# A change to a kernel

A Trainium2 kernel in raw Bass. Each change is traced through the code before it is run; then its result is given, and at the end why.

## The inputs

From the reference program:

~~~python
kernel_name = 'mk_vit_tower_d1_tok_img1024_r4_512eac'
~~~

The reference program's inputs, by name, type and shape:

~~~text
x: float32 [64, 3, 96, 96]
L0_tok_W: float32 [256, 768]
L0_tok_b: float32 [256]
L0_tok_cls_token: float32 [1, 1, 256]
L0_tok_pos_enc: float32 [1, 37, 256]
L0_attn_wq: float32 [256, 256]
L0_attn_wk: float32 [256, 256]
L0_attn_wv: float32 [256, 256]
L0_attn_wo: float32 [256, 256]
L0_attn_w1: float32 [256, 704]
L0_attn_w2: float32 [704, 256]
L0_attn_w3: float32 [256, 704]
L0_attn_ln1_g: float32 [256]
L0_attn_ln1_b: float32 [256]
L0_attn_ln2_g: float32 [256]
L0_attn_ln2_b: float32 [256]
L0_ffn_gate_wi: float32 [256, 1024]
L0_ffn_gate_bi: float32 [1024]
L0_ffn_gate_wo: float32 [1024, 256]
L0_ffn_gate_bo: float32 [256]
L0_ffn_exp_wi: float32 [8, 256, 1024]
L0_ffn_exp_bi: float32 [8, 1024]
L0_ffn_exp_wo: float32 [8, 1024, 256]
L0_ffn_exp_bo: float32 [8, 256]
~~~

## The kernel

This version passes the check below. Parts that the changes do not touch are left out, as marked.

~~~python
from contextlib import ExitStack
import concourse.bass as bass
from concourse import mybir
import numpy as np
F32 = mybir.dt.float32
BF16 = mybir.dt.bfloat16
U32 = mybir.dt.uint32
ALU = mybir.AluOpType
ACT = mybir.ActivationFunctionType
AX = mybir.AxisListType
P = 128
IMAGES, CH, SIDE, PATCH = 64, 3, 96, 16
GRID = SIDE // PATCH
SEQ = GRID * GRID + 1
D = 256
DM = D // P
HEADS, HD = 16, 16
HIDDEN = 704
GLU = [min(P, HIDDEN - P * i) for i in range((HIDDEN + P - 1) // P)]
EXPERTS, FF = 8, 1024
FT = FF // P
PK = CH * PATCH * PATCH // P
GROUPS = 4
GI = IMAGES // GROUPS
GT = GI * SEQ
HALF = GT // 2
TILES = [(a, min(P, GT - a)) for a in range(0, GT, P)]
NT = len(TILES)
BATCHES = (range(0, 3), range(3, NT))
PAIRS = GI // 2
PITCH = 64
TOKENS = IMAGES * SEQ
SLOTS = 64
EBUFS = 4
CHUNKS = TOKENS // SLOTS
ROW = D + EXPERTS
LAMBDA, ALPHA = 1.0507009873554805, 1.6732632423543772
LA = LAMBDA * ALPHA
EPS = 1e-5
NEG = -1.0e30
STORES = 2
PRIMED = 16
C_ID, C_TRI, C_MASK = 0, P, 2 * P
C_COS = C_MASK + 8 * SEQ
C_SIN = C_COS + NT * HD
C_IOTA = C_SIN + NT * HD
C_TOK = C_IOTA + NT * EXPERTS
C_HEAD = C_TOK + NT
C_PAR = C_HEAD + 4
C_PAD = C_PAR + 2
C_LNLA = C_PAD + SLOTS
C_ALL = C_LNLA + 1
def constants():
# ... lines 54 to 57 left out
    key = np.tile(np.arange(SEQ), 8)
# ... lines 59 to 75 left out
DENSE = [0, 1, 2, 3]
SCORE = [4, 6]
PATCH_STEPS = range(0, CH)
EMBED_STEPS = (4, 7)
# ... lines 80 to 94 left out
def each_tile(kind):
    return [(kind, t) for t in range(NT)]
def back_jobs(front):
    def halves(turned, kinds, per):
        return [j for n in range(2) for j in [(turned, t) for t in BATCHES[n]] + [(k, n * per + f) for f in range(per) for k in kinds]]
    return (
        list(attention_steps(front)) + each_tile("wo") + [("embed", i) for i in range(len(EMBED_STEPS), 2 * DM)] * front
        + halves("a2", ("glu", "up"), len(GLU)) + each_tile("w2") + each_tile("token") * front + halves("y", ("gate",), FT) + each_tile("logit")
        + (each_tile("a1") + each_tile("qk") + [("v", i) for i in range(PAIRS // 2)]) * front + [("pos", 0)] + each_tile("qkT") * front
    )
FIRST_JOBS = (
    [("patch", i) for i in range(2 * PK)] + [("embed", i) for i in range(2 * DM)] + each_tile("token") + each_tile("a1") + each_tile("qk")
    + [("v", i) for i in range(PAIRS // 2)] + each_tile("qkT")
)
def expert_steps():
    yield from (("xT", 0), ("xT", 1), ("mid", 0))
    for e in range(EXPERTS):
        if e + 2 < EXPERTS:
            yield ("xT", e + 2)
        if e + 1 < EXPERTS:
            yield ("mid", e + 1)
        yield ("down", e)
        if e:
            yield ("back", e - 1)
    yield ("back", EXPERTS - 1)
SETUP_JOBS = [("wt", i) for i in range(PK)] + [("small", 0), ("posT", 0)]
class Banks:
    def __init__(self):
        self.uses = [0] * 8
        self.jobs = {}
        self.turn = 0
        self.scores = 0
        self.section("setup", SETUP_JOBS, 1)
        self.section("first", FIRST_JOBS, 1)
        self.section("loop", back_jobs(True), GROUPS - 1)
        self.section("last", back_jobs(False), 1)
        self.section("count", [("all", 0)], 1)
        self.section("expert", list(expert_steps()), 0)
# ... lines 133 to 146 left out
        for job, (bank, before) in placed.items():
            self.jobs[(name,) + job] = (bank, base[bank] + before, count[bank])
        self.uses = [u + times * c for u, c in zip(base, count)]
    def bank(self, name, *job):
        return self.jobs[(name,) + job][0]
    def vacant(self, name, *job, g=0):
        bank, before, per = self.jobs[(name,) + job]
        return g * per + before
    def filled(self, name, *job, g=0):
        return self.vacant(name, *job, g=g) + 1
    emptied = filled
def build(nc, x, tok_W, tok_b, cls_token, pos_enc, wq, wk, wv, wo, w1, w2, w3, ln1_g, ln1_b, ln2_g, ln2_b,
# ... lines 159 to 161 left out
    with ctx:
        def sb(name, shape, dt=F32):
            return ctx.enter_context(nc.sbuf_tensor(name, shape, dt))
        def sem(name):
            return ctx.enter_context(nc.semaphore(name))
        rows = nc.dram_tensor("token_rows", [TOKENS + SLOTS, ROW], F32, kind="Internal").ap()
        lists = nc.dram_tensor("expert_lists", [EXPERTS * TOKENS, 1], U32, kind="Internal").ap()
        con = sb("con", [P, C_ALL])
        ident = con[:, C_ID:C_ID + P]
# ... lines 171 to 173 left out
        ones = sb("ones", [P, P])
        small_rows = sb("small_rows", [P, P])
        small = sb("small", [P, P])
        WT = sb("WT", [P, PK, D])
# ... lines 178 to 185 left out
        gwi_s = gate_area[:, 0:DM * FF].rearrange("p (k n) -> p k n", k=DM)
        gwo_s = gate_area[:, DM * FF:].rearrange("p (f n) -> p f n", f=FT)
        gbo_s = sb("gbo_s", [P, D])
        S_TB, S_CLS, S_G1, S_B1, S_G2, S_B2 = 0, 2, 4, 6, 8, 10
        S_GB = 12
        S_EB = S_GB + FT
        S_EO = S_EB + EXPERTS * FT
        S_ROWS = S_EO + EXPERTS * DM
        gate_exp_bias = sb("gate_exp_bias", [P, FT])
        gate_lin_bias = sb("gate_lin_bias", [P, FT])
        XC = PATCH * SIDE
        EW = DM * FF
        VN, KN = PAIRS * D, 2 * DM * 4 * 2 * SEQ
        arena = sb("arena", [P, 2 * XC + VN + KN])
        xin = arena[:, 0:2 * XC].rearrange("p (c n) -> p c n", c=2)
        V = arena[:, 2 * XC:2 * XC + VN].rearrange("p (i n) -> p i n", i=PAIRS)
# ... lines 202 to 225 left out
        probsT = sb("probsT", [P, 2, 2, 4 * P])
# ... lines 227 to 232 left out
        th = sb("th", [P, 4, HALF])
# ... lines 234 to 256 left out
        ewi = [a[:, 0:EW].rearrange("p (k n) -> p k n", k=DM) for a in expert_areas]
        ewo = [a[:, EW:2 * EW].rearrange("p (f n) -> p f n", f=FT) for a in expert_areas]
        most = sb("most", [P, 1])
        flag_u = sb("flag_u", [P, 1], U32)
        slot_tok = sb("slot_tok", [SLOTS, EXPERTS], U32)
        pad_row = sb("pad_row", [P, SLOTS], U32)
        zero_rows = sb("zero_rows", [SLOTS, ROW])
        xg = probs[:].rearrange("p a h n -> p (a h n)")[0:SLOTS, 0:EXPERTS * ROW].rearrange("p (b n) -> p b n", b=EXPERTS)
        turned = swapped[:].rearrange("p a n -> p (a n)")
        xT, dT = (turned[:, i * 2 * DM * SLOTS:(i + 1) * 2 * DM * SLOTS].rearrange("p (b m n) -> p b m n", b=2, m=DM) for i in range(2))
        ye = turned[0:SLOTS, 4 * DM * SLOTS:4 * DM * SLOTS + 2 * D].rearrange("p (b n) -> p b n", b=2)
        pre, ee, el = (qk[:, i, :].rearrange("p (f n) -> p f n", f=FT) for i in range(3))
        ehT = qk[:, 3:5, :].rearrange("p b (f n) -> p b f n", f=FT)
        ps = ctx.enter_context(nc.psum_tensor("ps", [P, 8, 512], F32))
        full = [sem(f"bank_filled{b}") for b in range(8)]
        free = [sem(f"bank_emptied{b}") for b in range(8)]
        waits_passed = sem("waits_passed")
# ... lines 274 to 276 left out
        small_in = sem("small_in")
# ... lines 278 to 303 left out
        row_out = sem("row_stored")
        list_out = sem("list_stored")
        flag_ready = sem("flag_ready")
        slots_in = sem("slots_in")
        gathered = [sem(f"rows_gathered{e}") for e in range(EXPERTS)]
        ew_in = [sem(f"expert_weights_in{b}") for b in range(EBUFS)]
        pre_ready = sem("expert_pre_ready")
        act_ready = sem("expert_act_ready")
        added = [sem(f"expert_rows_added{e}") for e in range(EXPERTS)]
        def bank(*job):
            return ps[:, banks.bank(*job), :]
        def turns_of(job, g):
            return g if job[0] in ("loop", "expert") else 0
        def full_of(eng, *job, g=0):
            eng.wait_ge(full[banks.bank(*job)], banks.filled(*job, g=turns_of(job, g)))
        def read_of(eng, *job, g=0):
            eng.wait_ge(free[banks.bank(*job)], banks.emptied(*job, g=turns_of(job, g)))
        def all_read(eng, S, kind, indices, g=0):
            last = {banks.bank(S, kind, i): i for i in indices}
            alone(eng)
            for i in last.values():
                read_of(eng, S, kind, i, g=g)
        def vacant_for(eng, *job, g=0):
            eng.wait_ge(free[banks.bank(*job)], banks.vacant(*job, g=turns_of(job, g)))
        def alone(eng):
            eng.sem_inc(waits_passed, 1)
        def filled(ins, *job):
            ins.then_inc(full[banks.bank(*job)], 1)
        def emptied(ins, *job):
            ins.then_inc(free[banks.bank(*job)], 1)
        def expert_passes(eng, body):
            body(0)
            eng.wait_ge(flag_ready, 1)
            more = eng.value_load(flag_u[0:1, 0:1], min_val=0, max_val=1)
            with eng.If(more > 0):
                with eng.Fori(1, CHUNKS) as c:
                    body(c)
        E = "expert"
        LAST = GROUPS - 1
        x_rows = x.rearrange("b c (n r) w -> c b n (r w)", r=PATCH)
        block = ctx.enter_context(nc.Block())
        def store(eng, dst, src, g, done):
            whole = NT - 1
            a, n = TILES[whole]
            eng.dma_start(dst[bass.ds(g * GT, whole * P), :].rearrange("(t p) d -> p t d", p=P), src[:, 0:whole, :]).then_inc(done, 16)
            eng.dma_start(dst[bass.ds(g * GT + a, n), :], src[0:n, whole, :]).then_inc(done, 16)
        @block.sync
        def _(sp):
# ... lines 352 to 357 left out
            pos_nat = h0[0:SEQ, 0, :]
            sp.dma_start(pos_nat, pos_enc[0]).then_inc(small_in, 16)
            for at, v in ((S_TB, tok_b), (S_G1, ln1_g), (S_B1, ln1_b), (S_G2, ln2_g), (S_B2, ln2_b), (S_GB, gate_bi)):
                n = v.shape[0] // P
                sp.dma_start(small_rows[at:at + n, :], v.rearrange("(n p) -> n p", p=P)).then_inc(small_in, 16)
            sp.dma_start(small_rows[S_CLS:S_CLS + DM, :], cls_token[0, 0, :].rearrange("(n p) -> n p", p=P)).then_inc(small_in, 16)
            sp.dma_start(small_rows[S_EB:S_EB + EXPERTS * FT, :], exp_bi.rearrange("e (n p) -> (e n) p", p=P)).then_inc(small_in, 16)
            sp.dma_start(small_rows[S_EO:S_EO + EXPERTS * DM, :], exp_bo.rearrange("e (n p) -> (e n) p", p=P)).then_inc(small_in, 16)
            sp.dma_start(wqk_s[:, :, 0:D], wq.rearrange("(k p) n -> p k n", p=P)).then_inc(weight_in, 16)
            sp.dma_start(wqk_s[:, :, D:2 * D], wk.rearrange("(k p) n -> p k n", p=P)).then_inc(weight_in, 16)
            sp.dma_start(wv_s[:], wv.rearrange("(k p) n -> p k n", p=P)).then_inc(weight_in, 16)
            sp.dma_start(wo_s[:], wo.rearrange("(k p) n -> p k n", p=P)).then_inc(weight_in, 16)
            sp.dma_start(w1_s, w1.rearrange("(k p) n -> p k n", p=P)).then_inc(weight_in, 16)
            sp.dma_start(w3_s, w3.rearrange("(k p) n -> p k n", p=P)).then_inc(weight_in, 16)
# ... lines 372 to 375 left out
            sp.dma_start(gwo_s, gate_wo.rearrange("(k p) n -> p k n", p=P)).then_inc(weight_in, 16)
            sp.dma_start(gbo_s[:], gate_bo.rearrange("(a n) -> a n", a=1).to_broadcast([P, D])).then_inc(weight_in, 16)
            sp.wait_ge(const_ready, 3)
            sp.dma_start(rows[TOKENS:TOKENS + SLOTS, :], zero_rows[:]).then_inc(row_out, 16)
            def load_patches(g, more):
                sp.wait_ge(xp_ready, g * CH + 1)
                alone(sp)
                sp.dma_start(xin[0:GI * GRID, 0, :], x_rows[2, bass.ds(g * GI, GI)]).then_inc(x_in[2], 16)
                if more:
                    sp.wait_ge(xp_ready, g * CH + 2)
                    alone(sp)
                    sp.dma_start(xin[0:GI * GRID, 1, :], x_rows[1, bass.ds((g + 1) * GI, GI)]).then_inc(x_in[1], 16)
                    sp.wait_ge(xp_ready, g * CH + 3)
                    alone(sp)
                    sp.dma_start(xin[0:GI * GRID, 0, :], x_rows[0, bass.ds((g + 1) * GI, GI)]).then_inc(x_in[0], 16)
            def store_group(g):
                for t in range(NT):
                    read_of(sp, "loop", "w2", t, g=g)
                    alone(sp)
                store(sp, out, H2, g, h2_out)
                sp.wait_ge(weights_ready, g + 1)
                alone(sp)
                store(sp, rows, y, g, row_out)
# ... lines 399 to 402 left out
            load_patches(LAST, False)
            store_group(LAST - 1)
            def load_expert(e):
                sp.dma_start(ewi[e % EBUFS], exp_wi[e].rearrange("(k p) n -> p k n", p=P)).then_inc(ew_in[e % EBUFS], 16)
                sp.dma_start(ewo[e % EBUFS], exp_wo[e].rearrange("(f p) n -> p f n", p=P)).then_inc(ew_in[e % EBUFS], 16)
            full_of(sp, "last", "out", 2 * PAIRS - 1)
            load_expert(0)
            full_of(sp, "last", "w2", NT - 1)
            load_expert(1)
            full_of(sp, "last", "logit", NT - 1)
            load_expert(2)
            load_expert(3)
            sp.wait_ge(list_out, PRIMED + 16 * 2 * NT * (GROUPS + 1))
            def body(c):
                if not isinstance(c, int):
                    for e in range(EBUFS):
                        full_of(sp, E, "down", e + EBUFS, g=c - 1)
                        alone(sp)
                        load_expert(e)
                    for e in range(EXPERTS):
                        sp.wait_ge(added[e], PRIMED + 16 * c)
                        alone(sp)
                sp.dma_start(slot_tok[:], lists.rearrange("(e t) o -> t e o", e=EXPERTS)[bass.ds(c * SLOTS, SLOTS), :, 0],
                             allow_slow_non_contiguous=True).then_inc(slots_in, 16)
                for e in range(EBUFS, EXPERTS):
                    full_of(sp, E, "down", e - EBUFS, g=c)
                    alone(sp)
                    load_expert(e)
# ... lines 431 to 434 left out
        def _(pe):
            def turn_tiles(S, job, src, g, f, tiles=range(NT)):
                for t in tiles:
                    a, n = TILES[t]
                    vacant_for(pe, S, job, t, g=g)
                    ready = {"a1": z1_ready, "a2": z2_ready, "y": y_ready}[job]
                    pe.wait_ge(ready, f * NT + t + 1)
                    for m in range(DM):
                        mm = pe.transpose(bank(S, job, t)[:, m * P:m * P + n], src[0:n, t, m * P:(m + 1) * P], ident[0:n, 0:n])
                    filled(mm, S, job, t)
            pe.wait_ge(con_in, 16)
            pe.wait_ge(tokw_in, 16)
            wnat = patT.rearrange("p k n -> p (k n)")[:, 0:DM * PK * P].rearrange("p (m f) -> p m f", m=DM)
            for k in range(PK):
                vacant_for(pe, "setup", "wt", k)
                for m in range(DM):
                    mm = pe.transpose(bank("setup", "wt", k)[:, m * P:(m + 1) * P], wnat[:, m, k * P:(k + 1) * P], ident)
                filled(mm, "setup", "wt", k)
            pe.wait_ge(small_in, 16 * 10)
            vacant_for(pe, "setup", "small", 0)
            filled(pe.transpose(bank("setup", "small", 0)[:, 0:S_ROWS], small_rows[0:S_ROWS, :], ident[0:S_ROWS, 0:S_ROWS]), "setup", "small", 0)
            vacant_for(pe, "setup", "posT", 0)
            for m in range(DM):
                mm = pe.transpose(bank("setup", "posT", 0)[:, m * SEQ:(m + 1) * SEQ], h0[0:SEQ, 0, m * P:(m + 1) * P], ident[0:SEQ, 0:SEQ])
            filled(mm, "setup", "posT", 0)
            pe.wait_ge(setup_done, 2)
            def patch(S, g, f, i):
                k, side = i // 2, i % 2
                c, upper = k // 2, k % 2
                if i % 4 == 0:
                    pe.wait_ge(xp_ready, f * CH + c + 1)
                vacant_for(pe, S, "patch", i, g=g)
                for j in range(3):
                    mm = pe.transpose(bank(S, "patch", i)[:, j * GI * GRID:(j + 1) * GI * GRID], xp[0:GI * GRID, upper, 3 * side + j, :],
                                      ident[0:GI * GRID, 0:GI * GRID])
                filled(mm, S, "patch", i)
            def embed(S, g, i):
                n, m = i // DM, i % DM
                vacant_for(pe, S, "embed", i, g=g)
                if i == 0:
                    all_read(pe, S, "patch", range(2 * PK), g)
                for k in range(PK):
                    mm = pe.matmul(bank(S, "embed", i)[:, 0:HALF], WT[:, k, m * P:(m + 1) * P], patT[:, k, n * HALF:(n + 1) * HALF],
                                   start=(k == 0), stop=(k == PK - 1))
                filled(mm, S, "embed", i)
            def tokens(S, g):
                for t, (a, n) in enumerate(TILES):
                    vacant_for(pe, S, "token", t, g=g)
                    if t in (0, 2):
                        all_read(pe, S, "embed", range(2 * DM if t else DM), g)
                    for m in range(DM):
                        mm = pe.transpose(bank(S, "token", t)[0:n, m * P:(m + 1) * P], h0T[:, m, a:a + n], ident)
                    filled(mm, S, "token", t)
# ... lines 488 to 505 left out
            def turn_queries(S, g, f):
                for t, (a, n) in enumerate(TILES):
                    vacant_for(pe, S, "qkT", t, g=g)
                    pe.wait_ge(qk_ready, f * NT + t + 1)
                    for m in range(2 * DM):
                        mm = pe.transpose(bank(S, "qkT", t)[:, m * P:m * P + n], qk[0:n, t, m * P:(m + 1) * P], ident[0:n, 0:n])
                    filled(mm, S, "qkT", t)
                all_read(pe, S, "qkT", range(NT), g)
            def position(S, g):
                vacant_for(pe, S, "pos", 0, g=g)
                pe.wait_ge(sel_ready, g + 1)
                before = bank(S, "pos", 0)[:, 0:NT * EXPERTS].rearrange("p (t e) -> p t e", e=EXPERTS)
                pe.matmul(before, tri, sel[:], start=True, stop=False, skip_group_check=True)
                for back in range(1, NT):
                    pe.matmul(before[:, back:NT, :], ones[:], sel[:, 0:NT - back, :], start=False, stop=False, skip_group_check=True)
                filled(pe.matmul(before, ones[:], selcum[:].rearrange("p (a e) -> p a e", a=1).to_broadcast([P, NT, EXPERTS]),
                                 start=False, stop=True, skip_group_check=True), S, "pos", 0)
            def back(S, g, front):
                for kind, i in attention_steps(front):
                    if kind == "patch":
# ... lines 526 to 605 left out
                for t, (a, n) in enumerate(TILES):
                    vacant_for(pe, S, "logit", t, g=g)
                    if t in (0, 2):
                        pe.wait_ge(hid_ready, g * 2 * FT + (FT if t == 0 else 2 * FT))
                    for f in range(FT):
                        mm = pe.matmul(bank(S, "logit", t)[0:n, 0:D], hidT[:, f, a:a + n], gwo_s[:, f, :], start=(f == 0), stop=(f == FT - 1))
# ... lines 612 to 630 left out
            def body(c):
                for kind, e in expert_steps():
                    vacant_for(pe, E, kind, e, g=c)
                    to = bank(E, kind, e)
                    if kind == "xT":
                        pe.wait_ge(gathered[e], 16 * (c + 1))
                        alone(pe)
                        for m in range(DM):
                            mm = pe.transpose(to[:, m * SLOTS:(m + 1) * SLOTS], xg[:, e, m * P:(m + 1) * P], ident[0:SLOTS, 0:SLOTS])
                    elif kind == "mid":
                        pe.wait_ge(ew_in[e % EBUFS], 32 * (c * (EXPERTS // EBUFS) + e // EBUFS + 1))
                        alone(pe)
                        read_of(pe, E, "xT", e, g=c)
                        for f in range(FT):
                            for k in range(DM):
                                mm = pe.matmul(to[:, f * SLOTS:(f + 1) * SLOTS], ewi[e % EBUFS][:, k, f * P:(f + 1) * P], xT[:, e % 2, k, :],
                                               start=(k == 0), stop=(k == DM - 1))
                    elif kind == "down":
                        pe.wait_ge(act_ready, c * EXPERTS + e + 1)
                        for m in range(DM):
                            for f in range(FT):
                                mm = pe.matmul(to[:, m * SLOTS:(m + 1) * SLOTS], ewo[e % EBUFS][:, f, m * P:(m + 1) * P], ehT[:, e % 2, f, :],
                                               start=(f == 0), stop=(f == FT - 1))
                    else:
                        read_of(pe, E, "down", e, g=c)
                        alone(pe)
                        for m in range(DM):
                            mm = pe.transpose(to[0:SLOTS, m * P:(m + 1) * P], dT[:, e % 2, m, :], ident)
                    filled(mm, E, kind, e)
            expert_passes(pe, body)
        @block.scalar
        def _(act):
            def turned(S, job, dst, g, scale=None, bias=None, tiles=range(NT)):
                for t in tiles:
                    a, n = TILES[t]
                    full_of(act, S, job, t, g=g)
                    if scale is None:
                        last = act.activation(dst[:, :, a:a + n], bank(S, job, t)[:, 0:DM * P].rearrange("p (m n) -> p m n", m=DM)[:, :, 0:n], ACT.Copy)
                    else:
                        for m in range(DM):
                            last = act.activation(dst[:, m, a:a + n], bank(S, job, t)[:, m * P:m * P + n], ACT.Identity,
                                                  scale=small[:, scale + m:scale + m + 1], bias=small[:, bias + m:bias + m + 1])
                    emptied(last, S, job, t)
# ... lines 674 to 676 left out
            def pixels(S, g, f, c):
                act.wait_ge(x_in[c], 16 * (f + 1))
                if c:
                    full_of(act, S, "patch", 4 * c - 1, g=g)
                for upper in range(2):
                    last = act.activation(xp[0:GI * GRID, upper, :, :].rearrange("p w (r x) -> p r w x", x=PATCH),
                                          xin[0:GI * GRID, c % 2, upper * 8 * SIDE:(upper + 1) * 8 * SIDE].rearrange("p (r w x) -> p r w x", w=GRID, x=PATCH),
                                          ACT.Copy)
                last.then_inc(xp_ready, 1)
            def patch(S, g, i):
                k, side = i // 2, i % 2
                full_of(act, S, "patch", i, g=g)
                dst = patT[:, k, :].rearrange("p (b s) -> p b s", s=SEQ)[:, :, 1:SEQ].rearrange("p b (n w) -> p b n w", w=GRID)
                src = bank(S, "patch", i)[:, 0:3 * GI * GRID].rearrange("p (w b n) -> p w b n", w=3, b=GI)
                for j in range(3):
                    last = act.activation(dst[:, :, :, 3 * side + j], src[:, j, :, :], ACT.Copy)
                emptied(last, S, "patch", i)
            def tokens(S, g):
                for t, (a, n) in enumerate(TILES):
                    full_of(act, S, "token", t, g=g)
                    if S == "loop":
                        read_of(act, S, "w2", t, g=g)
                    emptied(act.activation(h0[0:n, t, :], bank(S, "token", t)[0:n, 0:D], ACT.Copy), S, "token", t)
            def project(S, g):
                turned(S, "a1", a1T, g, S_G1, S_B1)
                for i in range(PAIRS // 2):
                    full_of(act, S, "v", i, g=g)
                    emptied(act.activation(V[:, 2 * i:2 * i + 2, :].rearrange("p a n -> p (a n)"), bank(S, "v", i), ACT.Copy), S, "v", i)
                for t, (a, n) in enumerate(TILES):
                    full_of(act, S, "qkT", t, g=g)
                    src = bank(S, "qkT", t).rearrange("p (m n) -> p m n", m=2 * DM)
                    act.activation(kT[:, :, a:a + n], src[:, DM:2 * DM, 0:n], ACT.Copy).then_inc(kT_ready, 1)
                    emptied(act.activation(qT[:, :, a:a + n], src[:, 0:DM, 0:n], ACT.Copy, scale=float(HD) ** -0.5), S, "qkT", t)
            def back(S, g, front):
                if front:
                    pixels(S, g, g + 1, 0)
                for s in range(PAIRS + 3):
# ... lines 714 to 729 left out
                    if s >= 3:
# ... lines 731 to 736 left out
                        src = ps[:, b:b + 2, 0:2 * 2 * SEQ].rearrange("p j (m e c) -> p m j e c", m=DM, e=2)
                        act.activation(even[:, i % 2, :, :].rearrange("p m (j c) -> p m j c", j=2), src[:, :, :, 0, :], ACT.Copy, scale=con[:, C_PAR:C_PAR + 1]).then_inc(even_ready, 1)
                for i in range(2 * len(GLU)):
                    f = i % len(GLU)
# ... lines 741 to 743 left out
                    if i >= 4:
                        read_of(act, S, "up", i - 4, g=g)
                    act.activation(th[0:GLU[f], i % 4, :], bank(S, "glu", i)[0:GLU[f], 0:HALF], ACT.Tanh, scale=0.5).then_inc(th_ready, 1)
                if front:
                    tokens(S, g)
                for i in range(2 * FT):
# ... lines 750 to 756 left out
                    act.activation(lin[:, i % 3, :], bank(S, "gate", i)[:, 0:HALF], ACT.Relu, scale=LAMBDA,
                                   bias=gate_lin_bias[:, f:f + 1]).then_inc(free[banks.bank(S, "gate", i)], 1)
                if front:
                    project(S, g)
# ... lines 761 to 775 left out
            def body(c):
                for kind, e in expert_steps():
                    if kind == "xT":
                        full_of(act, E, "xT", e, g=c)
                        emptied(act.activation(xT[:, e % 2, :, :].rearrange("p m n -> p (m n)"), bank(E, "xT", e)[:, 0:DM * SLOTS], ACT.Copy), E, "xT", e)
                    elif kind == "mid":
                        read_of(act, E, "mid", e, g=c)
                        act.activation(ee, pre, ACT.Exp, bias=con[:, C_LNLA:C_LNLA + 1])
                        act.activation(el, pre, ACT.Relu, scale=LAMBDA).then_inc(pre_ready, 1)
            expert_passes(act, body)
        @block.gpsimd
        def _(pool):
            pool.memset(ones[:], 1.0).then_inc(const_ready, 1)
            pool.memset(zero_rows[:], 0.0).then_inc(const_ready, 1)
            pool.memset(probs[:], 0.0)
# ... lines 791 to 801 left out
            pool.dma_start(lists.rearrange("(q c s) o -> q c (s o)", s=SLOTS, c=4),
                           pad_row[0:quarter, :].rearrange("q (a s) -> q a s", a=1).to_broadcast([quarter, 4, SLOTS])).then_inc(list_out, 16)
            pad = SLOTS // EXPERTS
            for b in range(EXPERTS):
                pool.dma_start(out[TOKENS + b * pad:TOKENS + (b + 1) * pad, :], zero_rows[0:pad, 0:D]).then_inc(added[b], 16)
            def inverse_deviation(which, g):
                for b, tiles in enumerate(BATCHES):
                    done = (g * 4 + which) * 2 + b + 1
                    own = slice(tiles[0], tiles[-1] + 1)
                    pool.wait_ge(var_ready, done)
                    alone(pool)
                    pool.tensor_scalar(var_eps[:, own], mv[:, own, 1], EPS, None, ALU.add).then_inc(pool_step, 1)
                    pool.wait_ge(pool_step, done)
                    pool.tensor_tensor(rstd[:, own], var_eps[:, own], minus_half[:, own], ALU.pow).then_inc(rstd_ready, 1)
            def project(S, g, f):
                for t in range(NT):
                    read_of(pool, S, "a1", t, g=g)
                alone(pool)
                pool.tensor_copy(a1P.rearrange("p m (i n) -> p m i n", n=PITCH)[:, :, :, 0:SEQ],
                                 a1T[:].rearrange("p m (i n) -> p m i n", n=SEQ)).then_inc(a1P_ready, 1)
                for t, (a, n) in enumerate(TILES):
                    read_of(pool, S, "qk", t, g=g)
                    pool.tensor_tensor(qk[0:n, t, :], qk[0:n, t, :], swapped[0:n, t % 2, :], ALU.add).then_inc(qk_ready, 1)
            def spread_keys(S, g, i):
                last_tile = min(NT - 1, ((i + 1) * 2 * SEQ - 1) // P)
                pool.wait_ge(kT_ready, g * NT + last_tile + 1)
                if i >= 2:
                    full_of(pool, S, "score", i - 2, g=g)
                for m in range(DM):
                    last = pool.tensor_tensor(
                        kx[:, i % 2, m, :, :],
                        kT[:, m:m + 1, i * 2 * SEQ:(i + 1) * 2 * SEQ].to_broadcast([P, 4, 2 * SEQ]),
                        con[:, C_HEAD:C_HEAD + 4].rearrange("p (h a) -> p h a", a=1).to_broadcast([P, 4, 2 * SEQ]), ALU.mult)
                last.then_inc(kx_ready, 1)
            def list_tile(t):
                n = TILES[t][1]
                for k in range(2):
                    pool.indirect_dma_start(out=lists, out_offset=bass.IndirectOffsetOnAxis(ap=dest[0:n, k, t:t + 1], axis=0),
                                            in_=tok[0:n, t:t + 1], in_offset=None, bounds_check=EXPERTS * TOKENS - 1,
                                            oob_is_err=False).then_inc(list_out, 16)
            def back(S, g, front):
                spread_keys(S, g, 0)
                for s in range(PAIRS):
# ... lines 845 to 847 left out
                    pool.tensor_tensor(probs[:, s % 3, :, 0:SEQ], probs[:, s % 3, :, 0:SEQ],
                                       share[:, s % 2, :].rearrange("p (h a) -> p h a", a=1).to_broadcast([P, 16, SEQ]),
                                       ALU.mult).then_inc(probs_ready, 1)
                    if s == 2:
                        pool.wait_ge(dest_ready, g + 1)
# ... lines 853 to 857 left out
                for t, (a, n) in enumerate(TILES):
                    read_of(pool, S, "wo", t, g=g)
                    pool.tensor_tensor(res[0:n, t, :], h0[0:n, t, :], h1[0:n, t, :], ALU.add).then_inc(res_ready, 1)
                inverse_deviation(3, g)
                if front:
# ... lines 863 to 876 left out
            def body(c):
                pool.wait_ge(slots_in, 16 * (c + 1))
                alone(pool)
                for e in range(EXPERTS):
                    pool.indirect_dma_start(out=xg[:, e, :], out_offset=None, in_=rows,
                                            in_offset=bass.IndirectOffsetOnAxis(ap=slot_tok[:, e:e + 1], axis=0)).then_inc(gathered[e], 16)
                for e in range(EXPERTS):
                    read_of(pool, E, "back", e, g=c)
                    if e:
                        pool.wait_ge(added[e - 1], PRIMED + 16 * (c + 1))
                    alone(pool)
                    pool.indirect_dma_start(out=out, out_offset=bass.IndirectOffsetOnAxis(ap=slot_tok[:, e:e + 1], axis=0),
                                            in_=ye[:, e % 2, :], in_offset=None, compute_op=ALU.add).then_inc(added[e], 16)
                pool.wait_ge(added[EXPERTS - 1], PRIMED + 16 * (c + 1))
            expert_passes(pool, body)
        @block.vector
        def _(dve):
            class Chain:
                def __init__(self, before):
                    self.before, self.n = before, 0
                def step(self, ins):
                    ins.then_inc(a_step, 1)
                    self.n += 1
                def wait(self):
                    dve.wait_ge(a_step, self.before + self.n)
            FIRST_STEPS, LOOP_STEPS = 5, 39
            def norm(which, dst, src, chain, ready, g, product=None):
                def statistics(t):
                    n = TILES[t][1]
                    return dve.bn_stats(stats[0:n, t, :], src[0:n, t, :])
# ... lines 907 to 945 left out
            dve.tensor_copy(tokf[:], con[:, C_TOK:C_TOK + NT])
            dve.tensor_copy(pad_row[:], con[:, C_PAD:C_PAD + SLOTS]).then_inc(const_ready, 1)
            full_of(dve, "setup", "small", 0)
            dve.tensor_copy(small[:, 0:S_ROWS], bank("setup", "small", 0)[:, 0:S_ROWS]).then_inc(free[banks.bank("setup", "small", 0)], 1)
            read_of(dve, "setup", "small", 0)
            dve.tensor_scalar(gate_exp_bias[:], small[:, S_GB:S_GB + FT], con[:, C_LNLA:C_LNLA + 1], None, ALU.add)
# ... lines 952 to 960 left out
            def embed(S, g, i):
                n, m = i // DM, i % DM
                full_of(dve, S, "embed", i, g=g)
                dst = h0T[:, m, n * HALF:(n + 1) * HALF].rearrange("p (b s) -> p b s", s=SEQ)
                src = bank(S, "embed", i)[:, 0:HALF].rearrange("p (b s) -> p b s", s=SEQ)
                dve.tensor_copy(dst[:, :, 0:1], posT[:, m:m + 1, 0:1].to_broadcast([P, GI // 2, 1]))
                emptied(dve.tensor_tensor(dst[:, :, 1:SEQ], src[:, :, 1:SEQ],
                                          posT[:, m:m + 1, 1:SEQ].to_broadcast([P, GI // 2, SEQ - 1]), ALU.add), S, "embed", i)
# ... lines 969 to 975 left out
                    def table(at):
                        return con[0:n, at + t * HD:at + (t + 1) * HD].rearrange("p (a c) -> p a c", a=1)
# ... lines 978 to 982 left out
            def hidden(S, g, half):
                for i in range(half * FT, (half + 1) * FT):
                    n, f = i // FT, i % FT
                    read_of(dve, S, "gate", i, g=g)
                    dve.scalar_tensor_tensor(hidT[:, f, n * HALF:(n + 1) * HALF], ex[:, i % 3, :], LA, lin[:, i % 3, :], ALU.subtract, ALU.min).then_inc(hid_ready, 1)
            def back(S, g, front):
# ... lines 989 to 1014 left out
                def attention_sum(t):
                    n = TILES[t][1]
                    full_of(dve, S, "wo", t, g=g)
                    emptied(dve.tensor_tensor(h1[0:n, t, :], bank(S, "wo", t)[0:n, 0:D], u[0:n, t, :], ALU.add), S, "wo", t)
# ... lines 1019 to 1032 left out
                def unit_sum(t):
                    n = TILES[t][1]
                    dve.wait_ge(res_ready, g * NT + t + 1)
                    full_of(dve, S, "w2", t, g=g)
                    emptied(dve.tensor_tensor(H2[0:n, t, :], bank(S, "w2", t)[0:n, 0:D], res[0:n, t, :], ALU.add), S, "w2", t)
# ... lines 1038 to 1068 left out
                ch.step(dve.tensor_tensor(wts[:], v8[:, :, 0:2], vinv[:].to_broadcast([P, NT, 2]), ALU.mult))
                dve.tensor_tensor(sel[:], pick[:, 0, :, :], pick[:, 1, :, :], ALU.add).then_inc(sel_ready, 1)
                ch.wait()
                for k in range(2):
                    ins = dve.tensor_tensor(part[:, k, :, :], pick[:, k, :, :], wts[:, :, k:k + 1].to_broadcast([P, NT, EXPERTS]), ALU.mult)
                ch.step(ins)
                ch.wait()
                dve.tensor_tensor(y[:, :, D:ROW], part[:, 0, :, :], part[:, 1, :, :], ALU.add).then_inc(weights_ready, 1)
                dve.wait_ge(weights_ready, g + 1)
                full_of(dve, S, "pos", 0, g=g)
# ... lines 1079 to 1090 left out
                ch.wait()
                dve.tensor_scalar(tokf[:], tokf[:], float(GT), None, ALU.add).then_inc(dest_ready, 1)
                assert not front or ch.n == LOOP_STEPS, ch.n
            for i in range(2 * DM):
# ... lines 1095 to 1105 left out
            full_of(dve, "count", "all", 0)
            dve.tensor_reduce(most[:], bank("count", "all", 0)[:, 0:EXPERTS], AX.X, ALU.max).then_inc(free[banks.bank("count", "all", 0)], 1)
            read_of(dve, "count", "all", 0)
            dve.tensor_scalar(flag_u[:], most[:], float(SLOTS), None, ALU.is_gt).then_inc(flag_ready, 1)
            def body(c):
                for kind, e in expert_steps():
                    if kind == "xT":
                        continue
                    full_of(dve, E, kind, e, g=c)
                    if kind == "mid":
                        bias = small[:, S_EB + e * FT:S_EB + (e + 1) * FT].rearrange("p (f a) -> p f a", a=1)
                        emptied(dve.tensor_tensor(pre, bank(E, "mid", e)[:, 0:FT * SLOTS].rearrange("p (f n) -> p f n", f=FT),
                                                  bias.to_broadcast([P, FT, SLOTS]), ALU.add), E, "mid", e)
                        dve.wait_ge(pre_ready, c * EXPERTS + e + 1)
                        dve.scalar_tensor_tensor(ehT[:, e % 2, :, :], ee, LA, el, ALU.subtract, ALU.min).then_inc(act_ready, 1)
                    elif kind == "down":
                        bias = small[:, S_EO + e * DM:S_EO + (e + 1) * DM].rearrange("p (m a) -> p m a", a=1)
                        emptied(dve.tensor_tensor(dT[:, e % 2, :, :], bank(E, "down", e)[:, 0:DM * SLOTS].rearrange("p (m n) -> p m n", m=DM),
                                                  bias.to_broadcast([P, DM, SLOTS]), ALU.add), E, "down", e)
                    else:
                        if e >= 2:
                            dve.wait_ge(added[e - 2], PRIMED + 16 * (c + 1))
                        elif not isinstance(c, int):
                            dve.wait_ge(added[EXPERTS - 2 + e], PRIMED + 16 * c)
                        emptied(dve.tensor_scalar(ye[:, e % 2, :], bank(E, "back", e)[0:SLOTS, 0:D],
                                                  xg[:, e, D + e:D + e + 1], None, ALU.mult), E, "back", e)
            expert_passes(dve, body)
_INS = ['x', 'L0_tok_W', 'L0_tok_b', 'L0_tok_cls_token', 'L0_tok_pos_enc', 'L0_attn_wq', 'L0_attn_wk', 'L0_attn_wv', 'L0_attn_wo',
        'L0_attn_w1', 'L0_attn_w2', 'L0_attn_w3', 'L0_attn_ln1_g', 'L0_attn_ln1_b', 'L0_attn_ln2_g', 'L0_attn_ln2_b',
        'L0_ffn_gate_wi', 'L0_ffn_gate_bi', 'L0_ffn_gate_wo', 'L0_ffn_gate_bo', 'L0_ffn_exp_wi', 'L0_ffn_exp_bi', 'L0_ffn_exp_wo', 'L0_ffn_exp_bo']
def kernel(**inputs):
    import numpy as _np
# ... lines 1138 to 1142 left out
    for name in _INS:
        a = _np.ascontiguousarray(inputs[name])
        arrays[f"in_{name}"] = a
        args.append(nc.dram_tensor(f"in_{name}", a.shape, _mybir.dt.from_np(a.dtype), kind="ExternalInput").ap())
    arrays["const"] = constants()
    args.append(nc.dram_tensor("const", arrays["const"].shape, F32, kind="ExternalInput").ap())
    args.append(nc.dram_tensor("out_0", (TOKENS + SLOTS, D), F32, kind="ExternalOutput").ap())
# ... lines 1150 to 1153 left out
~~~

## The check

Each version is built for the chip and then run in the instruction-level simulator with its race detector on. The run must end, and the outputs must be finite and agree with the reference within bounds. A version can fail by a data race, a semaphore race, a deadlock, NaN or inf, wrong values, a read of memory that it has not written, or a refusal by the build. The simulator fills memory that was never written with NaN and refuses most reads of bytes that still belong to an earlier tile. The race detector takes semaphore waits and drains, with what follows from them, as order. Queue order serves between TensorE's matmuls and transposes, except in the row-tile case below; on another engine it does not order a compute instruction's write after an earlier compute instruction's read, whatever the distance. It also counts as data races, when nothing orders them, two engines on one PSUM bank and 32-partition quadrant, reads included; two matmuls from different row tiles of one tiling mode into one bank and quadrant; and two Pool instructions in which different Q7 cores both read or both write the same 16 partitions, the cores being counted from each operand's start partition. A wait on an engine's compute instruction covers its earlier compute instructions. Most reads of SBUF or PSUM bytes last written under another tensor's name are refused, padding included.

## Change 1, to the kernel above

~~~diff
--- before.py
+++ after.py
@@ -107,16 +107,16 @@
     + [("v", i) for i in range(PAIRS // 2)] + each_tile("qkT")
 )
 def expert_steps():
-    yield from (("xT", 0), ("xT", 1), ("mid", 0))
+    yield from (("xT", 0), ("xT", 1), ("mid", 0), ("mid", 1), ("hid", 0))
     for e in range(EXPERTS):
         if e + 2 < EXPERTS:
             yield ("xT", e + 2)
         if e + 1 < EXPERTS:
-            yield ("mid", e + 1)
+            yield ("mid", 2 * e + 2)
+            yield ("mid", 2 * e + 3)
         yield ("down", e)
-        if e:
-            yield ("back", e - 1)
-    yield ("back", EXPERTS - 1)
+        if e + 1 < EXPERTS:
+            yield ("hid", e + 1)
 SETUP_JOBS = [("wt", i) for i in range(PK)] + [("small", 0), ("posT", 0)]
 class Banks:
     def __init__(self):
@@ -189,8 +189,7 @@
         S_TB, S_CLS, S_G1, S_B1, S_G2, S_B2 = 0, 2, 4, 6, 8, 10
         S_GB = 12
         S_EB = S_GB + FT
-        S_EO = S_EB + EXPERTS * FT
-        S_ROWS = S_EO + EXPERTS * DM
+        S_ROWS = S_EB + EXPERTS * FT
         gate_exp_bias = sb("gate_exp_bias", [P, FT])
         gate_lin_bias = sb("gate_lin_bias", [P, FT])
         XC = PATCH * SIDE
@@ -263,8 +262,10 @@
         zero_rows = sb("zero_rows", [SLOTS, ROW])
         xg = probs[:].rearrange("p a h n -> p (a h n)")[0:SLOTS, 0:EXPERTS * ROW].rearrange("p (b n) -> p b n", b=EXPERTS)
         turned = swapped[:].rearrange("p a n -> p (a n)")
-        xT, dT = (turned[:, i * 2 * DM * SLOTS:(i + 1) * 2 * DM * SLOTS].rearrange("p (b m n) -> p b m n", b=2, m=DM) for i in range(2))
-        ye = turned[0:SLOTS, 4 * DM * SLOTS:4 * DM * SLOTS + 2 * D].rearrange("p (b n) -> p b n", b=2)
+        xT = turned[:, 0:2 * DM * SLOTS].rearrange("p (b m n) -> p b m n", b=2, m=DM)
+        ye = turned[0:SLOTS, 2 * DM * SLOTS:2 * DM * SLOTS + 2 * D].rearrange("p (b n) -> p b n", b=2)
+        raw = th[:].rearrange("p b n -> p (b n)")[0:SLOTS, 0:FF]
+        ebo = probsT[:].rearrange("p a r n -> p (a r n)")[0:1, :].rearrange("p (e n) -> p e n", e=EXPERTS)
         pre, ee, el = (qk[:, i, :].rearrange("p (f n) -> p f n", f=FT) for i in range(3))
         ehT = qk[:, 3:5, :].rearrange("p b (f n) -> p b f n", f=FT)
         ps = ctx.enter_context(nc.psum_tensor("ps", [P, 8, 512], F32))
@@ -307,6 +308,7 @@
         slots_in = sem("slots_in")
         gathered = [sem(f"rows_gathered{e}") for e in range(EXPERTS)]
         ew_in = [sem(f"expert_weights_in{b}") for b in range(EBUFS)]
+        ebo_in = sem("expert_biases_in")
         pre_ready = sem("expert_pre_ready")
         act_ready = sem("expert_act_ready")
         added = [sem(f"expert_rows_added{e}") for e in range(EXPERTS)]
@@ -362,7 +364,6 @@
                 sp.dma_start(small_rows[at:at + n, :], v.rearrange("(n p) -> n p", p=P)).then_inc(small_in, 16)
             sp.dma_start(small_rows[S_CLS:S_CLS + DM, :], cls_token[0, 0, :].rearrange("(n p) -> n p", p=P)).then_inc(small_in, 16)
             sp.dma_start(small_rows[S_EB:S_EB + EXPERTS * FT, :], exp_bi.rearrange("e (n p) -> (e n) p", p=P)).then_inc(small_in, 16)
-            sp.dma_start(small_rows[S_EO:S_EO + EXPERTS * DM, :], exp_bo.rearrange("e (n p) -> (e n) p", p=P)).then_inc(small_in, 16)
             sp.dma_start(wqk_s[:, :, 0:D], wq.rearrange("(k p) n -> p k n", p=P)).then_inc(weight_in, 16)
             sp.dma_start(wqk_s[:, :, D:2 * D], wk.rearrange("(k p) n -> p k n", p=P)).then_inc(weight_in, 16)
             sp.dma_start(wv_s[:], wv.rearrange("(k p) n -> p k n", p=P)).then_inc(weight_in, 16)
@@ -406,6 +407,7 @@
                 sp.dma_start(ewi[e % EBUFS], exp_wi[e].rearrange("(k p) n -> p k n", p=P)).then_inc(ew_in[e % EBUFS], 16)
                 sp.dma_start(ewo[e % EBUFS], exp_wo[e].rearrange("(f p) n -> p f n", p=P)).then_inc(ew_in[e % EBUFS], 16)
             full_of(sp, "last", "out", 2 * PAIRS - 1)
+            sp.dma_start(ebo, exp_bo.rearrange("(a e) n -> a e n", a=1)).then_inc(ebo_in, 16)
             load_expert(0)
             full_of(sp, "last", "w2", NT - 1)
             load_expert(1)
@@ -450,7 +452,7 @@
                 for m in range(DM):
                     mm = pe.transpose(bank("setup", "wt", k)[:, m * P:(m + 1) * P], wnat[:, m, k * P:(k + 1) * P], ident)
                 filled(mm, "setup", "wt", k)
-            pe.wait_ge(small_in, 16 * 10)
+            pe.wait_ge(small_in, 16 * 9)
             vacant_for(pe, "setup", "small", 0)
             filled(pe.transpose(bank("setup", "small", 0)[:, 0:S_ROWS], small_rows[0:S_ROWS, :], ident[0:S_ROWS, 0:S_ROWS]), "setup", "small", 0)
             vacant_for(pe, "setup", "posT", 0)
@@ -638,24 +640,27 @@
                         for m in range(DM):
                             mm = pe.transpose(to[:, m * SLOTS:(m + 1) * SLOTS], xg[:, e, m * P:(m + 1) * P], ident[0:SLOTS, 0:SLOTS])
                     elif kind == "mid":
-                        pe.wait_ge(ew_in[e % EBUFS], 32 * (c * (EXPERTS // EBUFS) + e // EBUFS + 1))
+                        x, half = e // 2, e % 2
+                        if half == 0:
+                            pe.wait_ge(ew_in[x % EBUFS], 32 * (c * (EXPERTS // EBUFS) + x // EBUFS + 1))
+                            alone(pe)
+                            read_of(pe, E, "xT", x, g=c)
+                        for k in range(DM):
+                            mm = pe.matmul(to[0:SLOTS, :], xT[:, x % 2, k, :], ewi[x % EBUFS][:, k, half * FF // 2:(half + 1) * FF // 2],
+                                           start=(k == 0), stop=(k == DM - 1))
+                    elif kind == "hid":
+                        all_read(pe, E, "mid", (2 * e, 2 * e + 1), c)
                         alone(pe)
-                        read_of(pe, E, "xT", e, g=c)
                         for f in range(FT):
-                            for k in range(DM):
-                                mm = pe.matmul(to[:, f * SLOTS:(f + 1) * SLOTS], ewi[e % EBUFS][:, k, f * P:(f + 1) * P], xT[:, e % 2, k, :],
-                                               start=(k == 0), stop=(k == DM - 1))
-                    elif kind == "down":
+                            mm = pe.transpose(to[:, f * SLOTS:(f + 1) * SLOTS], raw[:, f * P:(f + 1) * P], ident[0:SLOTS, 0:SLOTS])
+                    else:
                         pe.wait_ge(act_ready, c * EXPERTS + e + 1)
-                        for m in range(DM):
-                            for f in range(FT):
-                                mm = pe.matmul(to[:, m * SLOTS:(m + 1) * SLOTS], ewo[e % EBUFS][:, f, m * P:(m + 1) * P], ehT[:, e % 2, f, :],
-                                               start=(f == 0), stop=(f == FT - 1))
-                    else:
-                        read_of(pe, E, "down", e, g=c)
+                        if e == 0:
+                            pe.wait_ge(ebo_in, 16)
                         alone(pe)
-                        for m in range(DM):
-                            mm = pe.transpose(to[0:SLOTS, m * P:(m + 1) * P], dT[:, e % 2, m, :], ident)
+                        pe.matmul(to[0:SLOTS, 0:D], ones[0:1, 0:SLOTS], ebo[:, e, :], start=True, stop=False)
+                        for f in range(FT):
+                            mm = pe.matmul(to[0:SLOTS, 0:D], ehT[:, e % 2, f, :], ewo[e % EBUFS][:, f, :], start=False, stop=(f == FT - 1))
                     filled(mm, E, kind, e)
             expert_passes(pe, body)
         @block.scalar
@@ -779,7 +784,11 @@
                         full_of(act, E, "xT", e, g=c)
                         emptied(act.activation(xT[:, e % 2, :, :].rearrange("p m n -> p (m n)"), bank(E, "xT", e)[:, 0:DM * SLOTS], ACT.Copy), E, "xT", e)
                     elif kind == "mid":
-                        read_of(act, E, "mid", e, g=c)
+                        full_of(act, E, "mid", e, g=c)
+                        half = slice(e % 2 * FF // 2, (e % 2 + 1) * FF // 2)
+                        emptied(act.activation(raw[:, half], bank(E, "mid", e)[0:SLOTS, :], ACT.Copy), E, "mid", e)
+                    elif kind == "hid":
+                        read_of(act, E, "hid", e, g=c)
                         act.activation(ee, pre, ACT.Exp, bias=con[:, C_LNLA:C_LNLA + 1])
                         act.activation(el, pre, ACT.Relu, scale=LAMBDA).then_inc(pre_ready, 1)
             expert_passes(act, body)
@@ -881,7 +890,7 @@
                     pool.indirect_dma_start(out=xg[:, e, :], out_offset=None, in_=rows,
                                             in_offset=bass.IndirectOffsetOnAxis(ap=slot_tok[:, e:e + 1], axis=0)).then_inc(gathered[e], 16)
                 for e in range(EXPERTS):
-                    read_of(pool, E, "back", e, g=c)
+                    read_of(pool, E, "down", e, g=c)
                     if e:
                         pool.wait_ge(added[e - 1], PRIMED + 16 * (c + 1))
                     alone(pool)
@@ -1109,26 +1118,22 @@
             dve.tensor_scalar(flag_u[:], most[:], float(SLOTS), None, ALU.is_gt).then_inc(flag_ready, 1)
             def body(c):
                 for kind, e in expert_steps():
-                    if kind == "xT":
+                    if kind not in ("hid", "down"):
                         continue
                     full_of(dve, E, kind, e, g=c)
-                    if kind == "mid":
+                    if kind == "hid":
                         bias = small[:, S_EB + e * FT:S_EB + (e + 1) * FT].rearrange("p (f a) -> p f a", a=1)
-                        emptied(dve.tensor_tensor(pre, bank(E, "mid", e)[:, 0:FT * SLOTS].rearrange("p (f n) -> p f n", f=FT),
-                                                  bias.to_broadcast([P, FT, SLOTS]), ALU.add), E, "mid", e)
+                        emptied(dve.tensor_tensor(pre, bank(E, "hid", e).rearrange("p (f n) -> p f n", f=FT),
+                                                  bias.to_broadcast([P, FT, SLOTS]), ALU.add), E, "hid", e)
                         dve.wait_ge(pre_ready, c * EXPERTS + e + 1)
                         dve.scalar_tensor_tensor(ehT[:, e % 2, :, :], ee, LA, el, ALU.subtract, ALU.min).then_inc(act_ready, 1)
-                    elif kind == "down":
-                        bias = small[:, S_EO + e * DM:S_EO + (e + 1) * DM].rearrange("p (m a) -> p m a", a=1)
-                        emptied(dve.tensor_tensor(dT[:, e % 2, :, :], bank(E, "down", e)[:, 0:DM * SLOTS].rearrange("p (m n) -> p m n", m=DM),
-                                                  bias.to_broadcast([P, DM, SLOTS]), ALU.add), E, "down", e)
                     else:
                         if e >= 2:
                             dve.wait_ge(added[e - 2], PRIMED + 16 * (c + 1))
                         elif not isinstance(c, int):
                             dve.wait_ge(added[EXPERTS - 2 + e], PRIMED + 16 * c)
-                        emptied(dve.tensor_scalar(ye[:, e % 2, :], bank(E, "back", e)[0:SLOTS, 0:D],
-                                                  xg[:, e, D + e:D + e + 1], None, ALU.mult), E, "back", e)
+                        emptied(dve.tensor_scalar(ye[:, e % 2, :], bank(E, "down", e)[0:SLOTS, 0:D],
+                                                  xg[:, e, D + e:D + e + 1], None, ALU.mult), E, "down", e)
             expert_passes(dve, body)
 _INS = ['x', 'L0_tok_W', 'L0_tok_b', 'L0_tok_cls_token', 'L0_tok_pos_enc', 'L0_attn_wq', 'L0_attn_wk', 'L0_attn_wv', 'L0_attn_wo',
         'L0_attn_w1', 'L0_attn_w2', 'L0_attn_w3', 'L0_attn_ln1_g', 'L0_attn_ln1_b', 'L0_attn_ln2_g', 'L0_attn_ln2_b',
~~~

### Trace

1. The hunks, in order.
   - `expert_steps`: `mid` becomes two jobs per expert (16 in all). `hid` is new (8) and `back` is gone, so a pass has 40 bank jobs instead of 32.
   - `S_EO` is dropped and `S_ROWS` becomes 12+8+64 = 84.
   - `dT` is dropped and `ye` moves down in `swapped`. `raw` is a view of `th`, and `ebo` a view of `probsT`.
   - `ebo_in` is a new semaphore. The `exp_bo` load moves from `small_rows` to `ebo`, and the `small_in` threshold goes from 10 to 9.
   - TensorE body: `mid` puts tokens on partitions, `hid` transposes, `down` takes the bias through a one-row matmul.
   - ScalarE body: copies `mid` into `raw`, and Exp/Relu now follow `hid`.
   - Pool waits on `down`. VectorE handles `hid` and `down` only.

2. Order of jobs by hand. Start: xT0, xT1, mid0, mid1, hid0. Trip e=0: xT2, mid2, mid3, down0, hid1. Trip e=3: xT5, mid8, mid9, down3, hid4. Trip e=6: mid14, mid15, down6, hid7 (no xT, since 8 is not below 8). Trip e=7: down7 alone. Every index appears once: xT 0–7, mid 0–15, hid 0–7, down 0–7.

3. View sizes. GT = 16·37 = 592 and HALF = 296, so `th` has 4·296 = 1184 elements per partition and `raw` needs 1024. `probsT` has 2·2·512 = 2048, which is exactly 8·256 for `ebo`. `xT` is 2·2·64 = 256 wide. `ye` takes 256 to 768, and the old views reached 512+512 = 1024, so it fits without touching `xT`. All are F32 by `sb`'s default, and each view keeps its tensor's own name.

4. `small_in` count: pos_enc 1, six in the loop, cls 1, exp_bi 1, total 9 with `exp_bo` gone. `pe.wait_ge(small_in, 16 * 9)` needs exactly all of them. The transpose takes 84 rows and VectorE copies 84 columns; `S_EB` starts at 20 and ends at 84, so the `hid` bias slice stays inside.

5. Operands of `mid`. Stationary `xT[:, x % 2, k, :]` is [128,64], moving is [128,512], output [64,512] is one full bank. The Trainium skill's PSUM page limits a matmul to one bank, 512 fp32, so it is legal. `half * FF // 2` gives 0 and 512. Start falls on k=0 and stop on k=1.

6. Operands of `hid` and `down`. `hid` transposes [64,128] pieces with a 64×64 identity into [128,64]; eight fill 512 columns. `down` has stationary [128,64] and moving [128,256], contracting over f, output [64,256]. The bias matmul is [1,64] by [1,256] with `start=True`; the eight later ones use `start=False`. Both write the same partitions and columns, so per the PSUM page the first clears the bits and the rest add. Does K=1 create a different row tile in the same mode? It starts at partition 0, and the 128-row matmuls start there too; their tile sizes differ, so they are not two row tiles of one tiling mode. Algebraically the result is (bias + h·W), times the gate weight, as before.

7. `raw` has only one buffer. Can ScalarE write expert 1's halves while TensorE still transposes expert 0's? ScalarE's mid2 first does `full_of(act, E, "mid", e, g=c)`. On TensorE mid2 follows hid0, so that increment covers hid0's transposes. The middle case is the same: mid8 follows hid3. In the other direction, `all_read(pe, E, "mid", (2 * e, 2 * e + 1), c)` waits for both evacuations; if both shared a bank the dictionary keeps the later, whose count covers the earlier.

8. First write of `raw` against old users of `th`. The Tanh writes were ScalarE's, and their readers belong to the last unit phase. ScalarE's mid0 waits on TensorE, which waits on `gathered[0]`, after `slots_in`, after every `list_out`, whose final scatters follow `dest_ready` at the end of VectorE's last group. Thus VectorE's reads are ordered. Some of the th readers' lines are left out.

9. `ebo` against `probsT`. The DMA is issued after `full_of(sp, "last", "out", 2 * PAIRS - 1)`. A TensorE completion covers its earlier reads, and the writes of `probsT` precede the matmuls that use them. `attention_steps` is partly unseen, so that out 15 is the last reader cannot be read off directly; two outs for each of eight pairs, and the neighbouring reuse of attention buffers under the same wait, agree with it. On the reader's side `pe.wait_ge(ebo_in, 16)` at e=0 precedes every use, and the single DMA gives exactly 16. Nothing printed rewrites `probsT` later, so the second pass may reread it.

10. `xT` reuse: xT2 overwrites buffer 0, used by mid0 and mid1. ScalarE waits for `full` of xT2, and TensorE issued that after mid1. The half-1 `mid` has no wait on weights or xT, but half 0 on the same queue has passed them both.

11. Expert weights. `full_of(sp, E, "down", e - EBUFS, g=c)` covers mid of that expert, earlier on TensorE, and the `ewo` reads. For x=4, c=0 the threshold is 32·2 = 64, meaning four DMAs on slot 0, as loaded. For c=1, x=0 it is 32·3, after the reload. Correct on all trips.

12. `ehT`, `pre`, `ee`, `el`. VectorE writes `ehT[0]` at hid2 after `full` of hid2, which follows down1 and so down0's reads. `pre` at hid e follows `pre_ready` e from the previous trip. ScalarE rewrites `ee` after `read_of` hid e, an increment from VectorE's `pre` add, which comes after the previous `scalar_tensor_tensor`. `act_ready` counts c·8+e+1 as before.

13. The removed `back` took away a wait on `down` in TensorE and the read of `dT`. `ye` is now filled after `full_of` down, with `added[e - 2]` still guarding its buffer. The weight column of `xg` is covered because down e follows xT e, which waited for `gathered[e]`. Pool's `read_of(pool, E, "down", e, g=c)` follows that same VectorE write.

14. Cycle test. hid1 on TensorE needs ScalarE's mid2 and mid3; ScalarE reaches them after hid0's Exp/Relu, which needs VectorE's `pre` from hid0. down0, before hid1, needs act_ready 1, from VectorE after `pre_ready`. In the first pass VectorE's down0 needs TensorE's down0 only. Late: down7 needs hid7's activation, and VectorE at down7 needs `added[5]`, which Pool drives after VectorE's earlier down5. No loop. Bank placement is in left-out `section`; each job has one `filled` and one `emptied` on each side (xT and mid by ScalarE, hid and down by VectorE), so counts balance. With rotation over eight or four banks, each predecessor's reader runs without needing the waiting job.

15. Weighing. No fault follows from the printed lines. The riskiest new access is the single `raw` buffer, closed by `full_of(act, E, "mid", e, g=c)` following hid on TensorE; next is `ebo` over `probsT`, closed by the last-out wait. What remains uncertain is whether the unseen bank placement accepts the new kind. The forecast is a pass.

Verdict before the run: it passes the check (chance of passing: 83 in 100).

### Result

The version passed the check.

## Why change 1 passed

A near version deadlocked:

~~~text
DeadlockException: Deadlock detected!
simulate(): machine quiescent with 20 timeline(s) still parked — deadlock:
  core 0 I-220: parked on SemWait { wait: SyncWait { sync_type: semaphore, id: 102, ant_name: Some("bank_filled2"), wait_mode: sem_ge_imm, wait_value: Some(143), wait_reg: None }, receive_overhead_ns: 0 }
  core 0 I-2409: parked on SemWait { wait: SyncWait { sync_type: semaphore, id: 115, ant_name: Some("bank_emptied7"), wait_mode: sem_ge_imm, wait_value: Some(1), wait_reg: None }, receive_overhead_ns: 12 }
[cut]
~~~

From that version to this one:

~~~diff
--- before.py
+++ after.py
@@ -310,5 +310,4 @@
         ew_in = [sem(f"expert_weights_in{b}") for b in range(EBUFS)]
         ebo_in = sem("expert_biases_in")
-        raw_ready = sem("expert_raw_ready")
         pre_ready = sem("expert_pre_ready")
         act_ready = sem("expert_act_ready")
@@ -651,6 +650,5 @@
                                            start=(k == 0), stop=(k == DM - 1))
                     elif kind == "hid":
-                        alone(pe)
-                        pe.wait_ge(raw_ready, 2 * (c * EXPERTS + e) + 2)
+                        all_read(pe, E, "mid", (2 * e, 2 * e + 1), c)
                         alone(pe)
                         for f in range(FT):
@@ -789,5 +787,5 @@
                         full_of(act, E, "mid", e, g=c)
                         half = slice(e % 2 * FF // 2, (e % 2 + 1) * FF // 2)
-                        act.activation(raw[:, half], bank(E, "mid", e)[0:SLOTS, :], ACT.Copy).then_inc(raw_ready, 1)
+                        emptied(act.activation(raw[:, half], bank(E, "mid", e)[0:SLOTS, :], ACT.Copy), E, "mid", e)
                     elif kind == "hid":
                         read_of(act, E, "hid", e, g=c)
~~~

The easiest place to break was the accounting of the `mid` banks, since `mid` became sixteen jobs whose reader moved to ScalarE. Every job placed by `Banks` is counted as one use: `vacant_for(pe, E, kind, e, g=c)` waits for the emptied increments of all earlier uses of that bank. Each evacuation therefore has to increment `free` of its own bank.

The line that keeps this right is `emptied(act.activation(raw[:, half], ...), E, "mid", e)`. TensorE then waits for those same increments through `all_read(pe, E, "mid", (2 * e, 2 * e + 1), c)`.

The near version put `raw_ready` on that copy instead, so no `mid` bank was ever marked emptied. Its message shows an instruction parked on `bank_emptied7` at 1 and another on `bank_filled2` at 143. Likely the first is a wait for a count that the `mid` copies should have supplied, and the second waits for a fill queued behind it. The message names neither the job nor the engine, and the placement in `section` is not printed.

The deciding rule comes from the code: one `filled` and one `emptied` per job. Here xT and mid are emptied by ScalarE, hid and down by VectorE, so each job has its one increment.

On a chip. No chip run of this version is shown, and a pass in the simulator leaves that open.

The trace in hindsight. Step 14 decided it: "each job has one `filled` and one `emptied` on each side", which is exactly what the near version lacked; step 7 closed the single `raw` buffer. Recounted and right: 40 jobs against 32, 84 rows, nine `small_in` loads, 1184 elements in `th`, 2048 in `probsT`, `ye` from 256 to 768. Steps 8 and 9 lean on left-out readers of `th` and `probsT`, and step 14 on the unseen placement in `section`; the pass settles those doubts for the simulator's run only.

To carry over. When a change to this kernel adds a job kind to the bank schedule or moves its reader to another engine, check that each job increments its bank's filled and emptied semaphores exactly once, because later `vacant_for` counts assume it.
